# A change to a kernel

A Trainium2 kernel in Tile for eight cores. Each change is traced through the code before it is run; then its result is given, and at the end why.

## The inputs

From the reference program:

~~~python
kernel_name = 'mk_adj_resnorm_d2_adj_r2_97d3ad'
~~~

The reference program's inputs, by name, type and shape, before any split over the cores:

~~~text
x: bfloat16 [4096, 128]
adj: bfloat16 [4096, 4096]
L0_gnn_W_proj: bfloat16 [128, 128]
L0_gnn_b_proj: bfloat16 [128]
L0_gnn_W_gcn: bfloat16 [128, 128]
L0_gnn_b_gcn: bfloat16 [128]
L1_gnn_node_weight: bfloat16 [256, 128]
L1_gnn_node_bias: bfloat16 [128]
L1_gnn_edge_weight: bfloat16 [128, 128]
L1_gnn_edge_bias: bfloat16 [128]
~~~

## The kernel

This version passes the check below.

~~~python
import concourse.bass as bass
from concourse import mybir
from concourse.masks import make_identity
BF = mybir.dt.bfloat16
F32 = mybir.dt.float32
ALU = mybir.AluOpType
ACTF = mybir.ActivationFunctionType
ENG = mybir.EngineType
GROUPS = [list(range(8))]
EPS = 1e-5
def input_shard_spec():
    return {
        "adj": (("core_a", "core_b", "hbm"), None),
        "x": (("core_a", "core_b", "hbm"), None),
    }
def kernel(tc, ins, outs):
    nc = tc.nc
    adj, x, out = ins["adj"], ins["x"], outs[0]
    with (
        tc.sbuf_pool(name="big", bufs=1) as big,
        tc.sbuf_pool(name="const", bufs=1) as const,
        tc.sbuf_pool(name="work", bufs=2) as work,
        tc.psum_pool(name="pw", bufs=2) as pw,
    ):
        row = lambda v: v.rearrange("(a o) -> a o", a=1)
        at = [big.tile([128, 32, 256], BF, name=f"at{h}") for h in range(2)]
        pm = [big.tile([128, 32, 256], BF, name=f"pm{h}") for h in range(2)]
        nm = [big.tile([128, 32, 256], BF, name=f"nm{h}") for h in range(2)]
        nats = {0: big.tile([128, 4096], BF, name="nat0"), 1: big.tile([128, 4096], BF, name="nat1")}
        nats[3] = nats[0]
        xT = const.tile([128, 512], BF, name="xT")
        h2T = const.tile([128, 512], BF, name="h2T")
        Gm = const.tile([128, 4, 128], BF, name="Gm")
        G = big.tile([128, 8, 4, 128], BF, name="G")
        S = [big.tile([128, 32, 128], BF, name=f"S{q}") for q in range(2)] * 2
        wp = const.tile([128, 128], BF, name="wp")
        wg = const.tile([128, 128], BF, name="wg")
        bp = const.tile([128, 1], BF, name="bp")
        wr = const.tile([128, 3, 128], BF, name="wr")
        wl = const.tile([128, 3, 128], BF, name="wl")
        wd = const.tile([128, 3, 128], BF, name="wd")
        bg = const.tile([128, 128], BF, name="bg")
        bne = const.tile([128, 128], BF, name="bne")
        diag = const.tile([128, 512], BF, name="diag")
        ones = const.tile([128, 128], BF, name="ones")
        ident = const.tile([128, 128], BF, name="ident")
        sel = const.tile([128, 2, 2, 128], BF, name="sel")
        xo = const.tile([128, 4, 128], BF, name="xo")
        mhalf = const.tile([128, 4], F32, name="mhalf")
        epst = const.tile([128, 1], F32, name="epst")
        warm = const.tile([128, 1], F32, name="warm")
        x1 = [const.tile([128, 2, 128], BF, name=f"x1{h}") for h in range(2)]
        xp = [const.tile([128, 2, 128], BF, name=f"xp{h}") for h in range(2)]
        every = [const.tile([128, 8, 2, 128], BF, name=f"every{h}") for h in range(2)]
        def load_t(q):
            nc.sync.dma_start_transpose(
                out=at[q // 2][:, :, (q % 2) * 128:(q % 2 + 1) * 128],
                in_=adj[q * 128:(q + 1) * 128, :])
        def load_n(q, g):
            nc.sync.dma_start(out=nats[q][:, g * 1024:(g + 1) * 1024], in_=adj[q * 128:(q + 1) * 128, g * 1024:(g + 1) * 1024])
        nc.sync.dma_start(out=xo[:], in_=x[:, :].rearrange("(t p) f -> p t f", p=128))
        nc.scalar.dma_start(out=wp[:], in_=ins["L0_gnn_W_proj"][:, :])
        nc.sync.dma_start(out=wg[:], in_=ins["L0_gnn_W_gcn"][:, :])
        nc.gpsimd.dma_start(out=bp[:], in_=ins["L0_gnn_b_proj"].rearrange("(p a) -> p a", a=1))
        make_identity(nc, ident[:])
        for g in range(4):
            load_n(0, g)
        for g in range(2):
            load_n(1, g)
        def ln_a(src):
            st = work.tile([128, 6], F32, name="st")
            mv = work.tile([128, 2], F32, name="mv")
            ve = work.tile([128, 1], F32, name="ve")
            rs = work.tile([128, 1], F32, name="rs")
            nc.vector.bn_stats(st[:], src)
            nc.vector.bn_aggr(mv[:], st[:])
            nc.vector.tensor_scalar(ve[:], mv[:, 1:2], EPS, None, ALU.add)
            nc.gpsimd.tensor_tensor(rs[:], ve[:], mhalf[:, 0:1], ALU.pow)
            return mv, rs
        def u_piece(q, g):
            h, o = q // 2, (q % 2) * 128
            src = at[h][:, g * 8:g * 8 + 8, o:o + 128]
            r = work.tile([128, 8, 128], BF, name="r", bufs=2)
            u = work.tile([128, 8, 128], BF, name="u", bufs=4)
            nc.vector.tensor_scalar(r[:], src, 0.0, None, ALU.max)
            nc.vector.tensor_tensor(u[:], r[:], src, ALU.mult)
            nc.scalar.activation(S[q][:, g * 8:g * 8 + 8, :], u[:], ACTF.Tanh)
        def l0_mm(q):
            ps = pw.tile([128, 512], F32, name="ps")
            nc.tensor.matmul(ps[:, :128], ones[:], bg[:], start=True, stop=False)
            for k in range(32):
                nc.tensor.matmul(ps[:, :128], S[q][:, k, :], G[:, k // 4, k % 4, :], start=False, stop=(k == 31))
            return ps
        def l0_ln_a(q, ps):
            y = work.tile([128, 128], F32, name="y")
            nc.vector.scalar_tensor_tensor(y[:], ps[:, :128], 0.0, xo[:, q, :], ALU.max, ALU.add)
            mv, rs = ln_a(y[:])
            return q, y, mv, rs
        def l0_ln_b(a):
            q, y, mv, rs = a
            nc.vector.tensor_scalar(xp[q // 2][:, q % 2, 0:127], y[:, 0:127], mv[:, 0:1], rs[:], ALU.subtract, ALU.mult)
            return lambda: nc.vector.tensor_scalar(x1[q // 2][:, q % 2, :], y[:], mv[:, 0:1], rs[:], ALU.subtract, ALU.mult)
        def mask(m, h, e):
            dst, op = ((None, None), (pm, ALU.is_gt), (nm, ALU.is_lt))[m]
            v = lambda a: a[:].rearrange("p (r e t) i -> p e r (t i)", e=2, t=2)[:, e]
            nc.vector.tensor_scalar(v(dst[h]), v(at[h]), 0.0, None, op)
        def exchange(dst, src, pat):
            with tc.collective(replica_groups=GROUPS, shared_outs=[dst], sems=1) as cc:
                n = cc.remote_dma_broadcast_einops(dst, src, remote_sem=cc.sems[0], repeat=pat)
                cc.wait_inc(cc.sems[0], n, acquire=[dst])
        def evac(eng, dst, src):
            if eng is nc.scalar:
                nc.scalar.copy(dst, src)
            else:
                nc.vector.tensor_copy(dst, src)
        with tc.manual_schedule(engines={ENG.PE, ENG.DVE, ENG.Activation}):
            with tc.psum_pool(name="pa", bufs=1, reuse_waits="tile") as pa:
                acc = [[pa.tile([128, 256], F32, name=f"acc0{h}") for h in range(2)]]
                mats = [at, pm, nm]
                def l1_mm(e, m, h):
                    for r in range(8):
                        for t in range(2):
                            k = r * 4 + e * 2 + t
                            nc.tensor.matmul(acc[m][h][:], every[e][:, r, t, :], mats[m][h][:, k, :],
                                             start=(e == 0 and r == 0 and t == 0), stop=(e == 1 and r == 7 and t == 1))
                def ev_piece(eng, q, g, tp):
                    o = (q % 2) * 128
                    evac(eng, at[q // 2][:, g * 8:(g + 1) * 8, o:o + 128], tp[:])
                nc.vector.memset(epst[:], EPS)
                nc.scalar.activation(warm[:], epst[:], ACTF.Tanh)
                nc.vector.memset(ones[:], 1.0)
                nc.vector.memset(bg[:], 0.0)
                nc.vector.memset(mhalf[:], -0.5)
                for h in range(2):
                    nc.vector.memset(xp[h][:], 1.0)
                nc.vector.memset(bne[:], 0.0)
                nc.vector.memset(diag[:], 0.0)
                nc.vector.memset(sel[:], 0.0)
                nc.gpsimd.dma_start(out=bg[0:1, :], in_=row(ins["L0_gnn_b_gcn"]))
                with tc.psum_pool(name="pe", bufs=1, reuse_waits="tile") as pe:
                    def tr(q, g):
                        tp = pe.tile([128, 8, 128], BF, name="tp", bufs=3)
                        for k in range(8):
                            kk = g * 8 + k
                            nc.tensor.transpose(tp[:, k, :], nats[q][:, kk * 128:(kk + 1) * 128], ident[:])
                        return tp
                    tp = pe.tile([128, 8, 128], BF, name="tp", bufs=3)
                    for t in range(4):
                        nc.tensor.transpose(tp[:, t, :], xo[:, t, :], ident[:])
                    nc.vector.tensor_copy(xT[:], tp[:, 0:4, :].rearrange("p a b -> p (a b)"))
                    ps = pe.tile([128, 512], F32, name="hps")
                    nc.tensor.matmul(ps[:], wp[:], xT[:], start=True, stop=True)
                    nc.scalar.activation(h2T[:], ps[:], ACTF.Tanh, bias=bp[:])
                    tps = {}
                    tps[0, 0] = tr(0, 0)
                    ev_piece(nc.vector, 0, 0, tps[0, 0])
                    ps = pe.tile([128, 512], F32, name="hps")
                    for t in range(4):
                        nc.tensor.matmul(ps[:, t * 128:(t + 1) * 128], h2T[:, t * 128:(t + 1) * 128], wg[:], start=True, stop=True)
                    nc.vector.tensor_copy(Gm[:].rearrange("p a b -> p (a b)"), ps[:])
                    nc.vector.memset(nats[1][:, 2048:2049], 0.0)
                    exchange(G[:], Gm[:], "R p t o -> S p R t o")
                    for g in (2, 3):
                        load_n(1, g)
                    load_t(2)
                    for g in range(1, 4):
                        tps[0, g] = tr(0, g)
                    for g in range(4):
                        load_n(3, g)
                    ev_piece(nc.scalar, 0, 1, tps[0, 1])
                    u_piece(0, 0)
                    ev_piece(nc.vector, 0, 2, tps[0, 2])
                    u_piece(0, 1)
                    ev_piece(nc.scalar, 0, 3, tps[0, 3])
                    u_piece(0, 2)
                    tps[1, 0] = tr(1, 0)
                    ev_piece(nc.vector, 1, 0, tps[1, 0])
                    u_piece(0, 3)
                    tps[1, 1] = tr(1, 1)
                    ev_piece(nc.scalar, 1, 1, tps[1, 1])
                    u_piece(1, 0)
                    ps0 = l0_mm(0)
                    tps[1, 2] = tr(1, 2)
                    ev_piece(nc.vector, 1, 2, tps[1, 2])
                    u_piece(1, 1)
                    tps[1, 3] = tr(1, 3)
                    ev_piece(nc.scalar, 1, 3, tps[1, 3])
                    u_piece(1, 2)
                    ln0 = l0_ln_a(0, ps0)
                    u_piece(1, 3)
                    ps1 = l0_mm(1)
                    u_piece(2, 0)
                    fin0 = l0_ln_b(ln0)
                    ln1 = l0_ln_a(1, ps1)
                    u_piece(2, 1)
                    fin1 = l0_ln_b(ln1)
                    exchange(every[0][:], xp[0][:], "R p t f -> S p R t f")
                    u_piece(2, 2)
                    for g in range(4):
                        tps[3, g] = tr(3, g)
                        ev_piece((nc.vector, nc.scalar)[g % 2], 3, g, tps[3, g])
                        if g == 1:
                            u_piece(2, 3)
                            l1_mm(0, 0, 0)
                    fin0()
                    fin1()
                with tc.psum_pool(name="pb", bufs=1, reuse_waits="tile") as pb:
                    for m in (1, 2):
                        acc.append([pb.tile([128, 256], F32, name=f"acc{m}{h}") for h in range(2)])
                    u_piece(3, 0)
                    ps2 = l0_mm(2)
                    u_piece(3, 1)
                    mask(1, 0, 0)
                    ln2 = l0_ln_a(2, ps2)
                    u_piece(3, 2)
                    fin2 = l0_ln_b(ln2)
                    u_piece(3, 3)
                    l1_mm(0, 0, 1)
                    mask(1, 1, 0)
                    l1_mm(0, 1, 0)
                    ps3 = l0_mm(3)
                    mask(2, 0, 0)
                    ln3 = l0_ln_a(3, ps3)
                    mask(2, 1, 0)
                    fin3 = l0_ln_b(ln3)
                    exchange(every[1][:], xp[1][:], "R p t f -> S p R t f")
                    fin2()
                    fin3()
                    l1_mm(0, 1, 1)
                    l1_mm(0, 2, 0)
                    l1_mm(0, 2, 1)
                    mask(1, 0, 1)
                    mask(1, 1, 1)
                    mask(2, 0, 1)
                    mask(2, 1, 1)
                    pid = nc.gpsimd.partition_id()
                    nw, ew = ins["L1_gnn_node_weight"], ins["L1_gnn_edge_weight"]
                    nc.scalar.dma_start(out=wr[:, 0, :], in_=ew[:, :])
                    nc.scalar.dma_start(out=wr[:, 1:3, :], in_=nw.rearrange("(s p) o -> p s o", s=2))
                    nc.scalar.dma_start(out=wl[:, 0, :], in_=ew[127:128, :].partition_broadcast(128))
                    for s in range(2):
                        nc.scalar.dma_start(out=wl[:, 1 + s, :], in_=nw[s * 128 + 127:s * 128 + 128, :].partition_broadcast(128))
                    nc.scalar.dma_start(out=bne[0:1, :], in_=row(ins["L1_gnn_node_bias"]))
                    nc.scalar.dma_start(out=bne[1:2, :], in_=row(ins["L1_gnn_edge_bias"]))
                    flat = adj[:, :].flatten()
                    body = flat[bass.ds(pid * 512, 511 * 4097)].rearrange("(a b) -> a b", b=4097)[:, 0:1].rearrange("a b -> b a")
                    last = flat[bass.ds(pid * 512 + 511 * 4097, 1)].rearrange("(a b) -> a b", b=1)
                    with nc.allow_non_contiguous_dma(reason="diagonal"):
                        for r in range(2):
                            nc.gpsimd.dma_start(out=diag[r:r + 1, 0:511], in_=body)
                            nc.gpsimd.dma_start(out=diag[r:r + 1, 511:512], in_=last)
                    for s in range(2):
                        for t in range(2):
                            nc.vector.tensor_copy(sel[:, s, t, s * 64:(s + 1) * 64], ident[:].rearrange("p (c u) -> p u c", u=2)[:, t, :])
                    nc.vector.tensor_tensor(wd[:], wr[:], wl[:], ALU.subtract)
                    allf = [const.tile([128, 8, 2, 128], BF, name=f"allf{h}") for h in range(2)]
                    nc.scalar.activation(warm[:], epst[:], ACTF.Sqrt)
                    for h in range(2):
                        l1_mm(1, 1, h)
                    for h in range(2):
                        ops = []
                        for t in range(2):
                            ps = pw.tile([128, 512], F32, name="ps") if h == 0 else acc[t][0]
                            ops.append(ps)
                            i0 = h * 256
                            nc.tensor.matmul(ps[:, :128], diag[:, i0:i0 + 256].rearrange("p (c u) -> p u c", u=2)[:, t, :], bne[:], start=True, stop=False)
                            for s in range(2):
                                nc.tensor.matmul(ps[:, :128], sel[:, s, t, :], x1[h][:, s, :], start=False, stop=False)
                        accs = work.tile([128, 3, 256], BF, name="accs")
                        nc.scalar.copy(accs[:, 1, :], acc[1][h][:])
                        l1_mm(1, 0, h)
                        nc.vector.tensor_copy(accs[:, 0, :], acc[0][h][:])
                        l1_mm(1, 2, h)
                        nc.vector.tensor_copy(accs[:, 2, :], acc[2][h][:])
                        fin = work.tile([128, 2, 128], BF, name="fin")
                        st = work.tile([128, 2, 6], F32, name="st2")
                        mv = work.tile([128, 2, 2], F32, name="mv2")
                        rs = work.tile([128, 2], F32, name="rs2")
                        for t in range(2):
                            for m in (1, 0, 2):
                                nc.tensor.matmul(ops[t][:, :128], accs[:, m, :].rearrange("p (c u) -> p u c", u=2)[:, t, :], wd[:, m, :], start=False, stop=(m == 2))
                            nc.vector.bn_stats(st[:, t, :], ops[t][:, :128])
                            nc.vector.bn_aggr(mv[:, t, :], st[:, t, :])
                        nc.scalar.activation(rs[:], mv[:, :, 1], ACTF.Sqrt, bias=epst[:])
                        nc.vector.reciprocal(rs[:], rs[:])
                        for t in range(2):
                            nc.vector.tensor_scalar(fin[:, t, :], ops[t][:, :128], mv[:, t, 0:1], rs[:, t:t + 1], ALU.subtract, ALU.mult)
                        exchange(allf[h][:], fin[:], "R p t f -> S p R t f")
                        nc.sync.dma_start(
                            out=out[:, :].rearrange("(r h p t) f -> h p r (t f)", r=8, h=2, t=2)[h],
                            in_=allf[h][:].rearrange("p r t f -> p r (t f)"))
~~~

## The check

Each version is built for the chip and then run in the instruction-level simulator with its race detector on. The run must end, and the outputs must be finite and agree with the reference within bounds. A version can fail by a data race, a semaphore race, a deadlock, NaN or inf, wrong values, a read of memory that it has not written, or a refusal by the build. The simulator fills memory that was never written with NaN and refuses most reads of bytes that still belong to an earlier tile. Tile gives a tile its slot at its first write; tiles of one tag take their slots in the order in which the code first writes them, while other ready work may be reordered; a deadlock over slots is found when the kernel is built.

## Change 1, to the kernel above

~~~diff
--- before.py
+++ after.py
@@ -58,15 +58,6 @@
                 in_=adj[q * 128:(q + 1) * 128, :])
         def load_n(q, g):
             nc.sync.dma_start(out=nats[q][:, g * 1024:(g + 1) * 1024], in_=adj[q * 128:(q + 1) * 128, g * 1024:(g + 1) * 1024])
-        nc.sync.dma_start(out=xo[:], in_=x[:, :].rearrange("(t p) f -> p t f", p=128))
-        nc.scalar.dma_start(out=wp[:], in_=ins["L0_gnn_W_proj"][:, :])
-        nc.sync.dma_start(out=wg[:], in_=ins["L0_gnn_W_gcn"][:, :])
-        nc.gpsimd.dma_start(out=bp[:], in_=ins["L0_gnn_b_proj"].rearrange("(p a) -> p a", a=1))
-        make_identity(nc, ident[:])
-        for g in range(4):
-            load_n(0, g)
-        for g in range(2):
-            load_n(1, g)
         def ln_a(src):
             st = work.tile([128, 6], F32, name="st")
             mv = work.tile([128, 2], F32, name="mv")
@@ -85,13 +76,15 @@
             nc.vector.tensor_scalar(r[:], src, 0.0, None, ALU.max)
             nc.vector.tensor_tensor(u[:], r[:], src, ALU.mult)
             nc.scalar.activation(S[q][:, g * 8:g * 8 + 8, :], u[:], ACTF.Tanh)
-        def l0_mm(q):
-            ps = pw.tile([128, 512], F32, name="ps")
-            nc.tensor.matmul(ps[:, :128], ones[:], bg[:], start=True, stop=False)
-            for k in range(32):
-                nc.tensor.matmul(ps[:, :128], S[q][:, k, :], G[:, k // 4, k % 4, :], start=False, stop=(k == 31))
-            return ps
-        def l0_ln_a(q, ps):
+        l0 = {}
+        def l0_mm(q, g):
+            if g == 0:
+                l0[q] = pw.tile([128, 512], F32, name="ps")
+                nc.tensor.matmul(l0[q][:, :128], ones[:], bg[:], start=True, stop=False)
+            for k in range(g * 8, g * 8 + 8):
+                nc.tensor.matmul(l0[q][:, :128], S[q][:, k, :], G[:, k // 4, k % 4, :], start=False, stop=(k == 31))
+        def l0_ln_a(q):
+            ps = l0[q]
             y = work.tile([128, 128], F32, name="y")
             nc.vector.scalar_tensor_tensor(y[:], ps[:, :128], 0.0, xo[:, q, :], ALU.max, ALU.add)
             mv, rs = ln_a(y[:])
@@ -113,7 +106,7 @@
                 nc.scalar.copy(dst, src)
             else:
                 nc.vector.tensor_copy(dst, src)
-        with tc.manual_schedule(engines={ENG.PE, ENG.DVE, ENG.Activation}):
+        with tc.manual_schedule(engines={ENG.PE, ENG.DVE, ENG.Activation, ENG.SP}):
             with tc.psum_pool(name="pa", bufs=1, reuse_waits="tile") as pa:
                 acc = [[pa.tile([128, 256], F32, name=f"acc0{h}") for h in range(2)]]
                 mats = [at, pm, nm]
@@ -127,6 +120,14 @@
                     o = (q % 2) * 128
                     evac(eng, at[q // 2][:, g * 8:(g + 1) * 8, o:o + 128], tp[:])
                 nc.vector.memset(epst[:], EPS)
+                nc.sync.dma_start(out=xo[:], in_=x[:, :].rearrange("(t p) f -> p t f", p=128))
+                nc.scalar.dma_start(out=wp[:], in_=ins["L0_gnn_W_proj"][:, :])
+                nc.sync.dma_start(out=wg[:], in_=ins["L0_gnn_W_gcn"][:, :])
+                make_identity(nc, ident[:])
+                nc.gpsimd.dma_start(out=bp[:], in_=ins["L0_gnn_b_proj"].rearrange("(p a) -> p a", a=1))
+                for g in range(4):
+                    load_n(0, g)
+                load_n(1, 0)
                 nc.scalar.activation(warm[:], epst[:], ACTF.Tanh)
                 nc.vector.memset(ones[:], 1.0)
                 nc.vector.memset(bg[:], 0.0)
@@ -134,16 +135,20 @@
                 for h in range(2):
                     nc.vector.memset(xp[h][:], 1.0)
                 nc.vector.memset(bne[:], 0.0)
-                nc.vector.memset(diag[:], 0.0)
                 nc.vector.memset(sel[:], 0.0)
                 nc.gpsimd.dma_start(out=bg[0:1, :], in_=row(ins["L0_gnn_b_gcn"]))
                 with tc.psum_pool(name="pe", bufs=1, reuse_waits="tile") as pe:
+                    tps = {}
                     def tr(q, g):
                         tp = pe.tile([128, 8, 128], BF, name="tp", bufs=3)
                         for k in range(8):
                             kk = g * 8 + k
                             nc.tensor.transpose(tp[:, k, :], nats[q][:, kk * 128:(kk + 1) * 128], ident[:])
-                        return tp
+                        tps[q, g] = tp
+                    def ev(eng, q, g):
+                        o = (q % 2) * 128
+                        evac(eng, at[q // 2][:, g * 8:(g + 1) * 8, o:o + 128], tps[q, g][:])
+                    V, A = nc.vector, nc.scalar
                     tp = pe.tile([128, 8, 128], BF, name="tp", bufs=3)
                     for t in range(4):
                         nc.tensor.transpose(tp[:, t, :], xo[:, t, :], ident[:])
@@ -151,79 +156,91 @@
                     ps = pe.tile([128, 512], F32, name="hps")
                     nc.tensor.matmul(ps[:], wp[:], xT[:], start=True, stop=True)
                     nc.scalar.activation(h2T[:], ps[:], ACTF.Tanh, bias=bp[:])
-                    tps = {}
-                    tps[0, 0] = tr(0, 0)
-                    ev_piece(nc.vector, 0, 0, tps[0, 0])
+                    tr(0, 0)
+                    ev(V, 0, 0)
                     ps = pe.tile([128, 512], F32, name="hps")
                     for t in range(4):
                         nc.tensor.matmul(ps[:, t * 128:(t + 1) * 128], h2T[:, t * 128:(t + 1) * 128], wg[:], start=True, stop=True)
-                    nc.vector.tensor_copy(Gm[:].rearrange("p a b -> p (a b)"), ps[:])
-                    nc.vector.memset(nats[1][:, 2048:2049], 0.0)
+                    nc.vector.tensor_copy(Gm[:, 0:2, :].rearrange("p a b -> p (a b)"), ps[:, 0:256])
+                    nc.scalar.copy(Gm[:, 2:4, :].rearrange("p a b -> p (a b)"), ps[:, 256:512])
+                    nc.vector.memset(nats[1][:, 1024:1025], 0.0)
                     exchange(G[:], Gm[:], "R p t o -> S p R t o")
-                    for g in (2, 3):
+                    for g in (1, 2, 3):
                         load_n(1, g)
                     load_t(2)
-                    for g in range(1, 4):
-                        tps[0, g] = tr(0, g)
+                    tr(0, 1)
+                    ev(A, 0, 1)
+                    u_piece(0, 0)
+                    tr(0, 2)
+                    u_piece(0, 1)
+                    tr(0, 3)
+                    ev(V, 0, 2)
+                    u_piece(0, 2)
                     for g in range(4):
                         load_n(3, g)
-                    ev_piece(nc.scalar, 0, 1, tps[0, 1])
-                    u_piece(0, 0)
-                    ev_piece(nc.vector, 0, 2, tps[0, 2])
-                    u_piece(0, 1)
-                    ev_piece(nc.scalar, 0, 3, tps[0, 3])
-                    u_piece(0, 2)
-                    tps[1, 0] = tr(1, 0)
-                    ev_piece(nc.vector, 1, 0, tps[1, 0])
+                    ev(A, 0, 3)
+                    tr(1, 0)
+                    ev(V, 1, 0)
                     u_piece(0, 3)
-                    tps[1, 1] = tr(1, 1)
-                    ev_piece(nc.scalar, 1, 1, tps[1, 1])
                     u_piece(1, 0)
-                    ps0 = l0_mm(0)
-                    tps[1, 2] = tr(1, 2)
-                    ev_piece(nc.vector, 1, 2, tps[1, 2])
+                    l0_mm(0, 0)
+                    l0_mm(0, 1)
+                    tr(1, 1)
+                    l0_mm(0, 2)
+                    ev(V, 1, 1)
+                    tr(1, 2)
+                    l0_mm(0, 3)
+                    tr(1, 3)
                     u_piece(1, 1)
-                    tps[1, 3] = tr(1, 3)
-                    ev_piece(nc.scalar, 1, 3, tps[1, 3])
+                    ev(A, 1, 2)
+                    ln0 = l0_ln_a(0)
                     u_piece(1, 2)
-                    ln0 = l0_ln_a(0, ps0)
+                    ev(V, 1, 3)
                     u_piece(1, 3)
-                    ps1 = l0_mm(1)
+                    fin0 = l0_ln_b(ln0)
+                    for g in range(4):
+                        l0_mm(1, g)
                     u_piece(2, 0)
-                    fin0 = l0_ln_b(ln0)
-                    ln1 = l0_ln_a(1, ps1)
+                    ln1 = l0_ln_a(1)
                     u_piece(2, 1)
                     fin1 = l0_ln_b(ln1)
                     exchange(every[0][:], xp[0][:], "R p t f -> S p R t f")
+                    tr(3, 0)
                     u_piece(2, 2)
-                    for g in range(4):
-                        tps[3, g] = tr(3, g)
-                        ev_piece((nc.vector, nc.scalar)[g % 2], 3, g, tps[3, g])
-                        if g == 1:
-                            u_piece(2, 3)
-                            l1_mm(0, 0, 0)
-                    fin0()
-                    fin1()
+                    ev(V, 3, 0)
+                    u_piece(2, 3)
+                    tr(3, 1)
+                    ev(A, 3, 1)
+                    tr(3, 2)
+                    ev(V, 3, 2)
+                    tr(3, 3)
+                    ev(A, 3, 3)
                 with tc.psum_pool(name="pb", bufs=1, reuse_waits="tile") as pb:
                     for m in (1, 2):
                         acc.append([pb.tile([128, 256], F32, name=f"acc{m}{h}") for h in range(2)])
                     u_piece(3, 0)
-                    ps2 = l0_mm(2)
+                    l1_mm(0, 0, 0)
+                    for g in range(4):
+                        l0_mm(2, g)
                     u_piece(3, 1)
                     mask(1, 0, 0)
-                    ln2 = l0_ln_a(2, ps2)
+                    ln2 = l0_ln_a(2)
                     u_piece(3, 2)
                     fin2 = l0_ln_b(ln2)
                     u_piece(3, 3)
                     l1_mm(0, 0, 1)
                     mask(1, 1, 0)
                     l1_mm(0, 1, 0)
-                    ps3 = l0_mm(3)
+                    for g in range(4):
+                        l0_mm(3, g)
+                    ln3 = l0_ln_a(3)
                     mask(2, 0, 0)
-                    ln3 = l0_ln_a(3, ps3)
+                    fin3 = l0_ln_b(ln3)
                     mask(2, 1, 0)
-                    fin3 = l0_ln_b(ln3)
+                    nc.vector.memset(diag[:], 0.0)
                     exchange(every[1][:], xp[1][:], "R p t f -> S p R t f")
+                    fin0()
+                    fin1()
                     fin2()
                     fin3()
                     l1_mm(0, 1, 1)
~~~

### Trace

1. The hunks, in order.
 - The opening DMAs (`xo`, `wp`, `wg`, `bp`, `load_n(0, g)`, `load_n(1, ...)`) and `make_identity` leave the place before the helpers.
 - `l0_mm(q)` becomes `l0_mm(q, g)`, eight matmuls per call. Its PSUM tile (tag `ps`, 2 bufs) is kept in the dict `l0`, and `l0_ln_a(q)` reads it from there.
 - `ENG.SP` joins the manual schedule.
 - The opening loads come back inside that schedule, with only `load_n(1, 0)` of `nats[1]`.
 - `memset(diag[:], 0.0)` leaves the start.
 - `tr` stores into `tps`, and `ev` replaces the calls of `ev_piece`.
 - The `Gm` copy is split between VectorE and ScalarE. The one-column memset moves from column 2048 to 1024, and `load_n(1, 1..3)` follow it.
 - The order of `tr`, `ev`, `u_piece` and `l0_mm` changes (tags `tp` 3 bufs, `r` 2, `u` 4; buffers `S`, `at`, `nats`).
 - `fin0()` and `fin1()` move from before pool `pb` to after `exchange(every[1][:], ...)`. `l1_mm(0, 0, 0)` moves into `pb`. `ln3` precedes `mask(2, 0, 0)`, and the `diag` memset follows `mask(2, 1, 0)`.

2. Opening loads: is any input read before its writer? `xo` is written by the first `nc.sync.dma_start` and read by `nc.tensor.transpose(tp[:, t, :], xo[:, t, :], ident[:])` further down. `wp`, `wg`, `bp` and `ident` are likewise written above their readers. `nats[0]` has all four 1024-column pieces before `tr(0, 0)`. `nats[1]` gets 0:1024 early and 1024:4096 after the exchange, ahead of `tr(1, 0)`. Each reader has its producer above it. The body of `make_identity` is left out.

3. SP in code order: can its queue block itself? The order of its loads is `xo`, `wg`, four `load_n(0, g)`, `load_n(1, 0)`, `load_n(1, 1..3)`, `load_t(2)`, four `load_n(3, g)`. `load_n(1, 1)` overwrites the column zeroed by `nc.vector.memset(nats[1][:, 1024:1025], 0.0)`, so it waits for that earlier memset. `load_n(3, 0)` overwrites `nats[0]`, whose last reader `tr(0, 3)` stands above it. No SP instruction there waits on something that itself needs a later SP load.

4. Split `Gm` copy: can VectorE and ScalarE collide in the `hps` bank? The tile is `[128, 512]` F32, 2048 bytes, one bank, read as columns 0:256 and 256:512 by two engines. The Trainium skill, on PSUM, says that even two reads of one bank and quadrant by different engines at once raise an error. Both copies read one Tile tensor, and Tile orders any same-bank pair of two engines within a tensor. Both operands are legal: fp32 PSUM in, bf16 SBUF out. The halves together write all of `Gm` before `exchange(G[:], Gm[:], ...)`.

5. Slots of `tp`, three of them.
 - `tr(0, 2)` needs the `xT` copy, which is above it.
 - `tr(1, 0)` needs `ev(A, 0, 1)`, above it; `tr(1, 1)` needs `ev(V, 0, 2)`, above; `tr(1, 3)` needs `ev(V, 1, 0)`, above.
 - `tr(3, 3)` needs `ev(V, 3, 0)`, above it.

 Every release precedes its taker in the code.

6. `S` is aliased, since `S[2]` is `S[0]`. `u_piece(2, 0)` overwrites group 0 of `S[0]` after `l0_mm(0, 0)` to `l0_mm(0, 3)`. `u_piece(3, 0)` overwrites `S[1]` after the four `l0_mm(1, g)`. `l0_mm(2, g)` follows `u_piece(2, 3)`, and `l0_mm(3, g)` follows `u_piece(3, 3)`. For `ps`, the third tile `l0[2]` takes the slot of `l0[0]`, whose only reader `l0_ln_a(0)` is above. The accumulation is `start=True` on the bias matmul, then k = 0..31 over four calls, with `stop` at 31. The transposes between them are in other banks, so the group's written-bits survive.

7. Moved closures: which tiles does `fin0` still hold? `l0_ln_b` returns `lambda: nc.vector.tensor_scalar(x1[q // 2][:, q % 2, :], y[:], mv[:, 0:1], rs[:], ALU.subtract, ALU.mult)`. That instruction is emitted only when the lambda is called, and it reads `y`, `mv` and `rs`. These come from `work`, opened with `bufs=2`, under the names `y`, `mv` and `rs`, and nothing in `l0_ln_a` or `ln_a` overrides the count.

8. Tag `y` by hand.
 - `l0_ln_a(0)` writes y(0) in slot 0. `l0_ln_a(1)` writes y(1) in slot 1.
 - `l0_ln_a(2)` writes y(2) through `nc.vector.scalar_tensor_tensor(y[:], ps[:, :128], 0.0, xo[:, q, :], ALU.max, ALU.add)`. Both slots are taken, so it needs y(0) or y(1) released.
 - A release depends on every accessor of the tile. The last accessor of y(0) is `fin0()`, and of y(1) `fin1()`.

 In the earlier code `fin0()` and `fin1()` stood right before `pb`, ahead of `ln2 = l0_ln_a(2, ps2)`, so the slots were free. Now they stand after `ln2`, `ln3`, both `fin` assignments and `exchange(every[1][:], ...)`.

9. Could the schedule lift `fin0` ahead of `l0_ln_a(2)`? Both are `nc.vector` instructions, and the block is `tc.manual_schedule(engines={ENG.PE, ENG.DVE, ENG.Activation, ENG.SP})`, so the VectorE order is the code's order. The write of y(2) waits for `fin0` or `fin1`, and each of those is behind it on the same in-order queue. `mv` repeats the cycle with `bn_aggr`, since mv(0) and mv(1) are also held by the two lambdas. `rs` is held too, though its writer is on GpSimd. The cycle is closed without any timing assumption.

10. Could it be a stale read instead? Tile does not hand a held slot to y(2), so y(0) is never overwritten before `fin0`. The effect is a wait that cannot be met, not a changed value.

11. Remaining places. The `diag` memset precedes the two-row `diag` DMAs and the `diag` matmuls in the code, so the rows land after the zeros. `l1_mm(0, 0, 0)` reads `every[0]` after its exchange, and `at[0]` is complete. PSUM stands at 2 + 2 + 3 + 1 = 8 banks with `pe` open, and 2 + 2 + 4 = 8 with `pb`. `x1[0]` is read only in the closing loop, after the moved `fin` calls, so the move is harmless for that data.

12. Weighing. The opening loads, the `tp` slots, the `Gm` split and the `S` reuse all close. The move of `fin0()` and `fin1()` past the third `l0_ln_a` does not: three `y` tiles are needed live with two slots on a fixed VectorE order. That is certain on every schedule, and a slot cycle is found at the build. The forecast is a deadlock at `l0_ln_a(2)`.

Verdict before the run: it deadlocks (chance of passing: 3 in 100).

### Result

The version deadlocked.

~~~text
concourse.bass_interp.DeadlockException: Deadlock detected!
Tile y_548 (needed by I-549, InstTensorScalarPtr from kernel.py::89) is waiting for a slot of tag 'y' (without tag= or offset=, a tile's tag is its name) of pool 'work' (bufs=2); all of that tag's slots are held by y_348, y_409.
If the tiles on a line above must be live at the same time, raise bufs= for their tag or give some of them another tag.
Core 0, ins I-554, InstBNStats from kernel.py::66 deadlocked waiting for instruction I-549, InstTensorScalarPtr from kernel.py::89 to complete in instruction I-554
Core 0, ins I-555, InstBNStatsAggregate from kernel.py::67 deadlocked waiting for instruction I-554, InstBNStats from kernel.py::66 to complete in instruction I-555
Core 0, ins I-556, InstTensorScalarPtr from kernel.py::68 deadlocked waiting for instruction I-555, InstBNStatsAggregate from kernel.py::67 to complete in instruction I-556
Core 0, ins I-557, InstTensorTensor from kernel.py::69 deadlocked waiting for instruction I-556, InstTensorScalarPtr from kernel.py::68 to complete in instruction I-557
Core 0, ins I-560, InstTensorScalarPtr from kernel.py::76 deadlocked waiting for instruction I-556, InstTensorScalarPtr from kernel.py::68 to start in instruction I-560
Core 0, ins I-561, InstTensorTensor from kernel.py::77 deadlocked waiting for instruction I-560, InstTensorScalarPtr from kernel.py::76 to complete in instruction I-561
Core 0, ins I-562, InstActivation from kernel.py::78 deadlocked waiting for instruction I-561, InstTensorTensor from kernel.py::77 to complete in instruction I-562
Core 0, ins I-563, InstTensorScalarPtr from kernel.py::94 deadlocked waiting for instruction I-549, InstTensorScalarPtr from kernel.py::89 to complete in instruction I-563
Core 0, ins I-563, InstTensorScalarPtr from kernel.py::94 deadlocked waiting for instruction I-555, InstBNStatsAggregate from kernel.py::67 to complete in instruction I-563
Core 0, ins I-563, InstTensorScalarPtr from kernels/til
~~~

## Why change 1 failed

Another version passed the same check. Against the failing version:

~~~diff
--- before.py
+++ after.py
@@ -60,9 +60,9 @@
             nc.sync.dma_start(out=nats[q][:, g * 1024:(g + 1) * 1024], in_=adj[q * 128:(q + 1) * 128, g * 1024:(g + 1) * 1024])
         def ln_a(src):
             st = work.tile([128, 6], F32, name="st")
-            mv = work.tile([128, 2], F32, name="mv")
+            mv = work.tile([128, 2], F32, name="mv", bufs=4)
             ve = work.tile([128, 1], F32, name="ve")
-            rs = work.tile([128, 1], F32, name="rs")
+            rs = work.tile([128, 1], F32, name="rs", bufs=4)
             nc.vector.bn_stats(st[:], src)
             nc.vector.bn_aggr(mv[:], st[:])
             nc.vector.tensor_scalar(ve[:], mv[:, 1:2], EPS, None, ALU.add)
@@ -85,7 +85,7 @@
                 nc.tensor.matmul(l0[q][:, :128], S[q][:, k, :], G[:, k // 4, k % 4, :], start=False, stop=(k == 31))
         def l0_ln_a(q):
             ps = l0[q]
-            y = work.tile([128, 128], F32, name="y")
+            y = work.tile([128, 128], F32, name="y", bufs=4)
             nc.vector.scalar_tensor_tensor(y[:], ps[:, :128], 0.0, xo[:, q, :], ALU.max, ALU.add)
             mv, rs = ln_a(y[:])
             return q, y, mv, rs
~~~

`y` comes from `work`, which has `bufs=2`. The lambda returned by `l0_ln_b` reads `y[:]`, `mv[:, 0:1]` and `rs[:]`, so a tile stays held until its `fin` call.

The change moves `fin0()` and `fin1()` from before pool `pb` to after `exchange(every[1][:], ...)`. `l0_ln_a(0)` and `l0_ln_a(1)` fill both slots, likely `y_348` and `y_409`. `l0_ln_a(2)` then writes its `y` with `nc.vector.scalar_tensor_tensor`, which fits the blocked I-549 and `y_548`. The releasers `fin0` and `fin1` are later VectorE instructions, and `manual_schedule` over `ENG.DVE` keeps code order. I-549 therefore waits for instructions behind it. I-554 to I-557 (the `ln_a` chain), I-560 to I-562 (likely `u_piece(3, 2)`) and I-563 stall behind it.

The deciding rule is that a slot is freed only after its tile's last access. That is how Tile releases a tile; the code shows which accesses come last, and the message agrees by naming the tag, pool and holders.

The repair gives `y`, `mv` and `rs` `bufs=4`. Four are live at `l0_ln_a(3)`, because `fin0` to `fin3` all come later, so the repair cures the cycle. `mv` and `rs` are held by the same lambdas; that they would block next is not run. In the kernel before the change, `fin0()` and `fin1()` ran before `ln2 = l0_ln_a(2, ps2)`, leaving two live tiles at most.

On a chip. The build stops while the instructions are being ordered, so no program exists and nothing reaches a chip.

The trace in hindsight. Steps 7 to 9 decided it: the lambda's late reads, two slots of `y`, and a fixed VectorE order. The message confirms the blocked tile, its tag and both holders, which also settles step 10: no slot was overwritten.

Step 1 is false in "eight matmuls per call": the call with `g == 0` issues nine, the bias matmul included; step 6 counts it.

Step 12 undercounts in "three `y` tiles are needed live": three suffice to block at `l0_ln_a(2)`, but the code as ordered needs four, since `fin2()` and `fin3()` also follow `l0_ln_a(3)`.

Step 9's `mv` cycle holds by the code but was not reached. The `make_identity` body in step 2 is left out. The passing version keeps the other reordered lines, and no second fault was named.

To carry over. When a deferred closure's call is moved later under a manual schedule, list every pool tile that it captures, count how many of each tag are live before the call, and compare that with the tag's `bufs`.
